# Completion tracking for the two-part load of the modulation weights `wt`, and the modulation matmuls that consume it

A Trainium2 kernel in raw Bass, reviewed for correctness before it was run.

## The reference

~~~python
import numpy as np
import jax
import jax.numpy as jnp
def _softmax(x, axis=-1):
    return jax.nn.softmax(x, axis=axis)
def _gelu(x):
    return jax.nn.gelu(x, approximate=True)
def _silu(x):
    return jax.nn.silu(x)
def _sigmoid(x):
    return jax.nn.sigmoid(x)
def _layernorm(x, axis=-1, eps=1e-05):
    m = jnp.mean(x, axis=axis, keepdims=True)
    v = jnp.var(x, axis=axis, keepdims=True)
    return (x - m) / jnp.sqrt(v + eps)
def _scatter_add(tgt, idx, src, axis=0):
    return tgt.at[idx].add(src)
def _segment_sum(src, seg, n):
    return jax.ops.segment_sum(src, seg, n)
kernel_name = 'mk_cond_seq_d2_seqx_r4_11c476'
def setup_inputs(seed: int=0):
    np.random.seed(seed)
    _w = jnp.asarray
    def _rec_inputs():
        import jax
        import jax.numpy as jnp
        _rk = jax.random.key(seed)
        x = 1.648e-05 + 1 * jax.random.normal(jax.random.fold_in(_rk, 1), (64, 64, 256), jnp.float32)
        _lenS = 64 - jax.random.randint(jax.random.fold_in(_rk, 7), (64,), 0, max(1, 64 // 4) + 1, jnp.int32)
        _lenS2 = 64 - jax.random.randint(jax.random.fold_in(_rk, 8), (64,), 0, max(1, 64 // 4) + 1, jnp.int32)
        cond_1024 = 0.00191187 + 0.999416 * jax.random.normal(jax.random.fold_in(_rk, 11), (64, 256), jnp.float32)
        _validS = jnp.arange(64)[None, :] < _lenS[:, None]
        _validS2 = jnp.arange(64)[None, :] < _lenS2[:, None]
        _causal = jnp.tril(jnp.ones((64, 64), dtype=bool))
        mask_BxSxSx11_ik0 = jnp.where(jnp.ones((64, 64, 64, 11), dtype=bool), 0, 1).astype(jnp.int32)
        return (x, cond_1024, mask_BxSxSx11_ik0)
    x, cond_1024, mask_BxSxSx11_ik0 = _rec_inputs()
    def _L0_cond_setup():
        import jax, jax.numpy as jnp
        import numpy as np
        NONGT = 20
        H = 16
        NEG = -9000000000000000.0
        def _gat_attention(self_feat, cond_adj, label_bias, Wq, bq, Wk, bk, Wout, bout):
            B, N, F = self_feat.shape
            ng = min(NONGT, N)
            dh = F // H
            kv = self_feat[:, :ng]
            qh = (self_feat @ Wq.T + bq).reshape(B, N, H, dh)
            kh = (kv @ Wk.T + bk).reshape(B, ng, H, dh)
            aff = jnp.einsum('bnhd,bmhd->bnhm', qh, kh) * (1.0 / np.sqrt(dh))
            mask = cond_adj[:, :, None, :] > 0
            aff = jnp.where(mask, aff, NEG) + label_bias[:, :, None, :]
            w = jax.nn.softmax(aff, axis=-1)
            out_t = jnp.einsum('bnhm,bmf->bnhf', w, kv)
            out = jnp.einsum('bnhf,hgf->bnhg', out_t, Wout) + bout.reshape(H, F // H)
            return out.reshape(B, N, F)
        def _forward(v, q, adj, W_self, b_self, w_bias, b_bias, Wq, bq, Wk, bk, Wout, bout):
            adj_f = adj.astype(jnp.float32)
            exp_v = v
            row_zero = exp_v.sum(-1) == 0
            q_exp = jnp.where(row_zero[..., None], 0.0, q[:, None, :])
            vcq = jnp.concatenate([exp_v, q_exp], axis=-1)
            self_feat = vcq @ W_self.T + b_self
            output = self_feat
            for d in range(2):
                A = adj_f if d == 0 else jnp.swapaxes(adj_f, 1, 2)
                A = A[:, :, :NONGT, :]
                cond = A.sum(-1)
                vb = A @ w_bias + b_bias
                output = output + _gat_attention(self_feat, cond, vb, Wq[d], bq[d], Wk[d], bk[d], Wout[d], bout[d])
            rel = jax.nn.relu(output)
            return exp_v + rel
        key = jax.random.key(seed)
        ks = jax.random.split(key, 8)
        B, N, L, F, Q = (64, 36, 11, 256, 256)
        IN = F + Q
        s = 0.02
        return {'v': jax.random.normal(ks[0], (B, N, F), jnp.float32), 'q': jax.random.normal(ks[1], (B, Q), jnp.float32), 'adj': jax.random.randint(ks[2], (B, N, N, L), 0, 2, jnp.int32), 'W_self': jax.random.normal(ks[3], (F, IN), jnp.float32) * s, 'b_self': jnp.zeros((F,), jnp.float32), 'w_bias': jax.random.normal(ks[4], (L,), jnp.float32) * s, 'b_bias': jnp.zeros((), jnp.float32), 'Wq': jax.random.normal(ks[5], (2, F, F), jnp.float32) * s, 'bq': jnp.zeros((2, F), jnp.float32), 'Wk': jax.random.normal(ks[6], (2, F, F), jnp.float32) * s, 'bk': jnp.zeros((2, F), jnp.float32), 'Wout': jax.random.normal(ks[7], (2, H, F // H, F), jnp.float32) * s, 'bout': jnp.zeros((2, F), jnp.float32)}
    _L0_cond_all = _L0_cond_setup()
    _L0_cond_in = {k: v for k, v in _L0_cond_all.items() if k in ('W_self', 'b_self', 'w_bias', 'b_bias', 'Wq', 'bq', 'Wk', 'bk', 'Wout', 'bout')}
    del _L0_cond_all
    def _L1_cond_setup():
        import jax, jax.numpy as jnp
        import numpy as np
        D = 256
        H = 16
        HD = D // H
        MLP = 4 * D
        def _lin(key, fin, fout):
            k1, k2 = jax.random.split(key)
            lim = 1.0 / np.sqrt(fin)
            W = jax.random.uniform(k1, (fin, fout), minval=-lim, maxval=lim, dtype=jnp.float32)
            b = jax.random.uniform(k2, (fout,), minval=-lim, maxval=lim, dtype=jnp.float32)
            return (W, b)
        def layernorm(x, g, b, eps=1e-05):
            mu = jnp.mean(x, axis=-1, keepdims=True)
            var = jnp.var(x, axis=-1, keepdims=True)
            return (x - mu) * jax.lax.rsqrt(var + eps) * g + b
        def attention(h, Wqkv, bqkv, Wproj, bproj):
            B, L, _ = h.shape
            qkv = (h @ Wqkv + bqkv).reshape(B, L, 3, H, HD)
            q, k, v = jnp.moveaxis(qkv, 2, 0)
            scale = HD ** (-0.5)
            attn = jnp.einsum('blhd,bmhd->bhlm', q, k) * scale
            attn = jax.nn.softmax(attn, axis=-1)
            out = jnp.einsum('bhlm,bmhd->blhd', attn, v).reshape(B, L, D)
            return out @ Wproj + bproj
        key = jax.random.key(seed)
        ks = jax.random.split(key, 10)
        x = jax.random.normal(ks[0], (4, 512, D), dtype=jnp.float32)
        time_emb = jax.random.normal(ks[1], (4, D), dtype=jnp.float32)
        Wqkv, bqkv = _lin(ks[2], D, 3 * D)
        Wproj, bproj = _lin(ks[3], D, D)
        W1, b1 = _lin(ks[4], D, MLP)
        W2, b2 = _lin(ks[5], MLP, D)
        Wt, bt = _lin(ks[6], D, 6 * D)
        g1 = jnp.ones((D,), jnp.float32)
        be1 = jnp.zeros((D,), jnp.float32)
        g2 = jnp.ones((D,), jnp.float32)
        be2 = jnp.zeros((D,), jnp.float32)
        return {'x': x, 'time_emb': time_emb, 'Wqkv': Wqkv, 'bqkv': bqkv, 'Wproj': Wproj, 'bproj': bproj, 'W1': W1, 'b1': b1, 'W2': W2, 'b2': b2, 'Wt': Wt, 'bt': bt, 'g1': g1, 'be1': be1, 'g2': g2, 'be2': be2}
    _L1_cond_all = _L1_cond_setup()
    _L1_cond_in = {k: v for k, v in _L1_cond_all.items() if k in ('Wqkv', 'bqkv', 'Wproj', 'bproj', 'W1', 'b1', 'W2', 'b2', 'Wt', 'bt', 'g1', 'be1', 'g2', 'be2')}
    del _L1_cond_all
    return {'x': x, 'cond_1024': cond_1024, 'mask_BxSxSx11_ik0': mask_BxSxSx11_ik0, 'L0_cond_W_self': _L0_cond_in['W_self'], 'L0_cond_b_self': _L0_cond_in['b_self'], 'L0_cond_w_bias': _L0_cond_in['w_bias'], 'L0_cond_b_bias': _L0_cond_in['b_bias'], 'L0_cond_Wq': _L0_cond_in['Wq'], 'L0_cond_bq': _L0_cond_in['bq'], 'L0_cond_Wk': _L0_cond_in['Wk'], 'L0_cond_bk': _L0_cond_in['bk'], 'L0_cond_Wout': _L0_cond_in['Wout'], 'L0_cond_bout': _L0_cond_in['bout'], 'L1_cond_Wqkv': _L1_cond_in['Wqkv'], 'L1_cond_bqkv': _L1_cond_in['bqkv'], 'L1_cond_Wproj': _L1_cond_in['Wproj'], 'L1_cond_bproj': _L1_cond_in['bproj'], 'L1_cond_W1': _L1_cond_in['W1'], 'L1_cond_b1': _L1_cond_in['b1'], 'L1_cond_W2': _L1_cond_in['W2'], 'L1_cond_b2': _L1_cond_in['b2'], 'L1_cond_Wt': _L1_cond_in['Wt'], 'L1_cond_bt': _L1_cond_in['bt'], 'L1_cond_g1': _L1_cond_in['g1'], 'L1_cond_be1': _L1_cond_in['be1'], 'L1_cond_g2': _L1_cond_in['g2'], 'L1_cond_be2': _L1_cond_in['be2']}
def reference(x, cond_1024, mask_BxSxSx11_ik0, L0_cond_W_self, L0_cond_b_self, L0_cond_w_bias, L0_cond_b_bias, L0_cond_Wq, L0_cond_bq, L0_cond_Wk, L0_cond_bk, L0_cond_Wout, L0_cond_bout, L1_cond_Wqkv, L1_cond_bqkv, L1_cond_Wproj, L1_cond_bproj, L1_cond_W1, L1_cond_b1, L1_cond_W2, L1_cond_b2, L1_cond_Wt, L1_cond_bt, L1_cond_g1, L1_cond_be1, L1_cond_g2, L1_cond_be2):
    import jax
    import jax.numpy as jnp
    def _L0_cond_ref(v, q, adj, W_self, b_self, w_bias, b_bias, Wq, bq, Wk, bk, Wout, bout):
        import jax, jax.numpy as jnp
        import numpy as np
        NONGT = 20
        H = 16
        NEG = -9000000000000000.0
        def _gat_attention(self_feat, cond_adj, label_bias, Wq, bq, Wk, bk, Wout, bout):
            B, N, F = self_feat.shape
            ng = min(NONGT, N)
            dh = F // H
            kv = self_feat[:, :ng]
            qh = (self_feat @ Wq.T + bq).reshape(B, N, H, dh)
            kh = (kv @ Wk.T + bk).reshape(B, ng, H, dh)
            aff = jnp.einsum('bnhd,bmhd->bnhm', qh, kh) * (1.0 / np.sqrt(dh))
            mask = cond_adj[:, :, None, :] > 0
            aff = jnp.where(mask, aff, NEG) + label_bias[:, :, None, :]
            w = jax.nn.softmax(aff, axis=-1)
            out_t = jnp.einsum('bnhm,bmf->bnhf', w, kv)
            out = jnp.einsum('bnhf,hgf->bnhg', out_t, Wout) + bout.reshape(H, F // H)
            return out.reshape(B, N, F)
        def _forward(v, q, adj, W_self, b_self, w_bias, b_bias, Wq, bq, Wk, bk, Wout, bout):
            adj_f = adj.astype(jnp.float32)
            exp_v = v
            row_zero = exp_v.sum(-1) == 0
            q_exp = jnp.where(row_zero[..., None], 0.0, q[:, None, :])
            vcq = jnp.concatenate([exp_v, q_exp], axis=-1)
            self_feat = vcq @ W_self.T + b_self
            output = self_feat
            for d in range(2):
                A = adj_f if d == 0 else jnp.swapaxes(adj_f, 1, 2)
                A = A[:, :, :NONGT, :]
                cond = A.sum(-1)
                vb = A @ w_bias + b_bias
                output = output + _gat_attention(self_feat, cond, vb, Wq[d], bq[d], Wk[d], bk[d], Wout[d], bout[d])
            rel = jax.nn.relu(output)
            return exp_v + rel
        return _forward(v, q, adj, W_self, b_self, w_bias, b_bias, Wq, bq, Wk, bk, Wout, bout)
    def _L1_cond_ref(x, time_emb, Wqkv, bqkv, Wproj, bproj, W1, b1, W2, b2, Wt, bt, g1, be1, g2, be2):
        import jax, jax.numpy as jnp
        import numpy as np
        D = 256
        H = 16
        HD = D // H
        MLP = 4 * D
        def _lin(key, fin, fout):
            k1, k2 = jax.random.split(key)
            lim = 1.0 / np.sqrt(fin)
            W = jax.random.uniform(k1, (fin, fout), minval=-lim, maxval=lim, dtype=jnp.float32)
            b = jax.random.uniform(k2, (fout,), minval=-lim, maxval=lim, dtype=jnp.float32)
            return (W, b)
        def layernorm(x, g, b, eps=1e-05):
            mu = jnp.mean(x, axis=-1, keepdims=True)
            var = jnp.var(x, axis=-1, keepdims=True)
            return (x - mu) * jax.lax.rsqrt(var + eps) * g + b
        def attention(h, Wqkv, bqkv, Wproj, bproj):
            B, L, _ = h.shape
            qkv = (h @ Wqkv + bqkv).reshape(B, L, 3, H, HD)
            q, k, v = jnp.moveaxis(qkv, 2, 0)
            scale = HD ** (-0.5)
            attn = jnp.einsum('blhd,bmhd->bhlm', q, k) * scale
            attn = jax.nn.softmax(attn, axis=-1)
            out = jnp.einsum('bhlm,bmhd->blhd', attn, v).reshape(B, L, D)
            return out @ Wproj + bproj
        tp = (jax.nn.silu(time_emb) @ Wt + bt)[:, None, :]
        shift_msa, scale_msa, gate_msa, shift_mlp, scale_mlp, gate_mlp = jnp.split(tp, 6, axis=-1)
        h = layernorm(x, g1, be1)
        h = h * (1.0 + scale_msa) + shift_msa
        h = attention(h, Wqkv, bqkv, Wproj, bproj)
        x = x + gate_msa * h
        h = layernorm(x, g2, be2)
        h = h * (1.0 + scale_mlp) + shift_mlp
        h = jax.nn.gelu(h @ W1 + b1, approximate=False) @ W2 + b2
        x = x + gate_mlp * h
        return x
    x = _L0_cond_ref(x, cond_1024, mask_BxSxSx11_ik0, L0_cond_W_self, L0_cond_b_self, L0_cond_w_bias, L0_cond_b_bias, L0_cond_Wq, L0_cond_bq, L0_cond_Wk, L0_cond_bk, L0_cond_Wout, L0_cond_bout)
    x = _L1_cond_ref(x, cond_1024, L1_cond_Wqkv, L1_cond_bqkv, L1_cond_Wproj, L1_cond_bproj, L1_cond_W1, L1_cond_b1, L1_cond_W2, L1_cond_b2, L1_cond_Wt, L1_cond_bt, L1_cond_g1, L1_cond_be1, L1_cond_g2, L1_cond_be2)
    return x
_drawn_inputs = setup_inputs
def setup_inputs(seed=0):
    import zlib
    import numpy as np
    out = dict(_drawn_inputs(seed))
    spreads = {'L0_cond_b_self': (0.0, 0.1),
     'L0_cond_bq': (0.0, 0.1),
     'L0_cond_bk': (0.0, 0.1),
     'L0_cond_bout': (0.0, 0.1),
     'L1_cond_g1': (1.0, 0.6),
     'L1_cond_be1': (0.0, 0.712),
     'L1_cond_g2': (1.0, 0.6),
     'L1_cond_be2': (0.0, 0.8)}
    factors = {'L1_cond_bqkv': 8.0,
     'L1_cond_bproj': 4.682,
     'L1_cond_b1': 8.0,
     'L1_cond_b2': 8.0,
     'L1_cond_bt': 5.127}
    for name, (base, spread) in spreads.items():
        noise = np.random.default_rng([zlib.crc32(name.encode()), seed]).standard_normal(out[name].shape)
        drawn = base * np.exp(spread * noise) if base else spread * noise
        out[name] = jnp.asarray(drawn.astype(out[name].dtype))
    for name, factor in factors.items():
        out[name] = (out[name] * factor).astype(out[name].dtype)
    return out
~~~

## The kernel before

This version failed with a semaphore race:

~~~text
SemaphoreRace: PE (I-812) waits for semaphore $108 d_t >= 16, which can be met by SP (I-64) (incremented it to 16) and also by SP (I-67) (incremented it to 32): on hardware the wait may pass after either.
~~~

Parts that the change does not touch are left out, as marked.

~~~python
from contextlib import ExitStack
import numpy as np
import concourse.bass as bass
import concourse.mybir as mybir
F32 = mybir.dt.float32
F32R = mybir.dt.float32r
I32 = mybir.dt.int32
ALU = mybir.AluOpType
ACT = mybir.ActivationFunctionType
AX = mybir.AxisListType
NB = 64
N = 64
T = NB * N
M = 20
L = 11
GB = 4
GT = GB * N
NG = NB // GB
NT = 2 * NG
NEG = -9000000000000000.0
EPS = 1e-05
VEC = {}
# ... lines 23 to 27 left out
NV = _at
ROWS = ("bself", "bo0", "bo1", "btg1", "bproj", "btg2", "b2")
HP = 32
VE = 4 * 17
TERMS = ((0, 0), (0, 1), (1, 0))
def build(nc, xT, x, adj, condT, wSx_in, wSq_in, wL0, wT, wA, wM1, wM2, vecs, rows, ident_in, out):
    def dram(name, shape):
        t = nc.dram_tensor(name, shape, F32)
        return t.ap() if hasattr(t, "ap") else t
    qb_mem = dram("qb_mem", [NB, 256])
    gate_mem = dram("gate_mem", [NB, 1024])
    ctx = ExitStack()
    with ctx:
        def sem(name):
            return ctx.enter_context(nc.semaphore(name))
        def sems(name, n):
            return [sem(f"{name}{i}") for i in range(n)]
        PS = ctx.enter_context(nc.psum_tensor("PS", [128, 8, 512], F32))
        def sb(name, shape, dt=F32, on=ctx):
            return on.enter_context(nc.sbuf_tensor(name, shape, dt))
        vec = sb("vec", [128, NV])
        ident = sb("ident", [128, 128])
        half = sb("half", [128, 2])
        mA1, mB1, mA2, mB2 = (sb(n, [128, 2, 64]) for n in ("mA1", "mB1", "mA2", "mB2"))
        bqs = sb("bqs", [128, 6])
        X = sb("X", [128, NT, 256])
        wQ = sb("wQ", [128, 2176])
        st = [sb(f"st{i}", [128, 6]) for i in range(2)]
        mv = [sb(f"mv{i}", [128, 2, 2]) for i in range(2)]
        rs = [sb(f"rs{i}", [128, 2]) for i in range(2)]
        wAr = sb("wAr", [128, 2, 2, 1024], F32R)
        xn = [sb(f"xn{i}", [128, 2, 256]) for i in range(2)]
        hf = [sb(f"hf{i}", [128, 2, GT]) for i in range(2)]
        h = [sb(f"h{i}", [128, 2, 2, GT], F32R) for i in range(2)]
        mx1 = [sb(f"mx1{i}", [128, 16]) for i in range(2)]
        rec1 = [sb(f"rec1{i}", [128, 16]) for i in range(2)]
        with ExitStack() as on:
            Kd1 = [sb(f"Kd1{i}", [128, 2, GB, 128], on=on) for i in range(2)]
            sb("gap2", [128, 2048], on=on)
            with ExitStack() as ga:
                Kd0 = [sb(f"Kd0{i}", [128, 4, GB, 80], on=ga) for i in range(2)]
                Q0 = [sb(f"Q0{i}", [128, 2, 2, GT], on=ga) for i in range(2)]
                sft = [sb(f"sft{i}", [128, 2, 256], on=ga) for i in range(4)]
                Vd0 = [sb(f"Vd0{i}", [128, GB, 8, VE], on=ga) for i in range(2)]
                t0 = [sb(f"t0{i}", [128, 4, 8, HP], on=ga) for i in range(2)]
                PT0 = [sb(f"PT0{i}", [128, 2, 512], on=ga) for i in range(2)]
                o0 = [sb(f"o0{i}", [128, 2, 2, 128], on=ga) for i in range(2)]
                u0 = [sb(f"u0{i}", [128, 256], on=ga) for i in range(2)]
                nz = [sb(f"nz{i}", [128, 1], on=ga) for i in range(2)]
                mx0 = [sb(f"mx0{i}", [128, 32], on=ga) for i in range(2)]
                rec0 = [sb(f"rec0{i}", [128, 2, 16], on=ga) for i in range(2)]
                vb = [sb(f"vb{i}", [128, 40], on=ga) for i in range(2)]
                cd = [sb(f"cd{i}", [128, 40], on=ga) for i in range(2)]
                bias = [[sb(f"bias{g}{i}", [128, 2, 40], on=ga) for i in range(2)] for g in range(2)]
                wSx = sb("wSx", [128, 2, 257], on=ga)
                xs = [sb(f"xs{i}", [128, 2, GT], on=ga) for i in range(3)]
                qbt = sb("qbt", [128, 2, 256], on=ga)
                wG = sb("wG", [128, 2, 1024], on=ga)
                boB = sb("boB", [128, 256], on=ga)
                ad = sb("ad", [128, 2, 440], I32, on=ga)
                adf = sb("adf", [128, 2, 440], on=ga)
                tmp = [sb(f"tmp{i}", [128, 40, L], on=ga) for i in range(2)]
                sfT = sb("sfT", [128, 2, 2, GT], on=ga)
                Kr = sb("Kr", [128, 2, 4, 80], on=ga)
                wqr = sb("wqr", [128, 2, 2, 512], F32R, on=ga)
                sfr = sb("sfr", [128, 2, 2, GT], F32R, on=ga)
            with ExitStack() as sa:
                E1 = [sb(f"E1{i}", [128, 16, N], on=sa) for i in range(2)]
                PT1 = [sb(f"PT1{i}", [128, 8, 128], on=sa) for i in range(2)]
                sb("gap0", [128, 512], on=sa)
                w1r = sb("w1r", [128, 2, 2, 1024], F32R, on=sa)
                w2r = sb("w2r", [128, 2, 8, 256], F32R, on=sa)
                with ExitStack() as wst:
                    wms = sb("wms", [128, 4096], on=wst)
                g2 = [sb("g20", [128, 2, 8, GT], F32R, on=sa)]
                sb("gap1", [128, 400], on=sa)
                k1 = [sb(f"k1{i}", [128, 2, GT], on=sa) for i in range(2)]
                q1 = [sb(f"q1{i}", [128, 2, GT], on=sa) for i in range(2)]
                o1 = [sb(f"o1{i}", [128, 256], on=sa) for i in range(2)]
                oTf = sb("oTf", [128, 2, GT], on=sa)
                oT = sb("oT", [128, 2, 2, GT], F32R, on=sa)
                gt = [sb(f"gt{i}", [128, 2, 512], on=sa) for i in range(2)]
                y1 = sb("y1", [128, 2, 256], on=sa)
                y2 = [sb(f"y2{i}", [128, 256], on=sa) for i in range(2)]
                g32 = [sb(f"g32{i}", [128, 2, GT], on=sa) for i in range(2)]
                gtm = [sb(f"gtm{i}", [128, 2, 512], on=sa) for i in range(2)]
        with ExitStack() as on:
            g2.append(sb("g21", [128, 2, 8, GT], F32R, on=on))
        wqs = wQ[:, 0:1024].rearrange("p (j n) -> p j n", j=2)
        wAs = wQ[:, 0:2048].rearrange("p (j n) -> p j n", j=2)
        Vd1 = [wQ[:, 1088 * i:1088 * i + 1088].rearrange("p (b k e) -> p b k e", b=GB, k=8) for i in range(2)]
        wm1 = wms[:, 0:2048].rearrange("p (j n) -> p j n", j=2)
        wm2 = wms[:, 2048:4096].rearrange("p (j n) -> p j n", j=8)
        Xw = X[:, :, :].rearrange("p t f -> p (t f)")
        wt = Xw[:, 5120:8192].rearrange("p (j n) -> p j n", j=2)
        wSq = Xw[:, 4608:5120].rearrange("p (j n) -> p j n", j=2)
        cT = Xw[:, 4352:4480].rearrange("p (j b) -> p j b", j=2)
        cE = Xw[:, 4480:4608].rearrange("p (j b) -> p j b", j=2)
        rowB = Xw[0:64, 3328:4352]
        gS = Xw[0:64, 2304:3328]
        qS = Xw[0:64, 2048:2304]
        TP = Xw[:, 1536:2048].rearrange("p (c b) -> p c b", c=8)
        boT = Xw[:, 1024:1536]
        qbs = Xw[:, 0:1024].rearrange("p (g i f) -> p g i f", g=2, i=2)
        d_c, d_sq, d_sx, d_vec, d_gk, d_gv, d_gq, d_id, d_t, d_rows, d_qbm, d_gm, d_out = (
            sem(n) for n in ("d_c", "d_sq", "d_sx", "d_vec", "d_gk", "d_gv", "d_gq", "d_id", "d_t", "d_rows",
                             "d_qbm", "d_gm", "d_out"))
        d_ad = sem("d_ad")
        d_q, d_m1, d_m2 = (sems(n, 4) for n in ("d_q", "d_m1", "d_m2"))
        d_qb = sem("d_qb")
        d_x, d_xt, d_kd0, d_kd1, d_gt, d_gtm = (
            sems(n, k) for n, k in (("d_x", 3), ("d_xt", 2), ("d_kd0", 2), ("d_kd1", 2),
                                    ("d_gt", 2), ("d_gtm", 2)))
        s_qbm, s_qd, s_mod, s_gatem, s_self, s_tsf, s_K, s_V, s_Q, s_S, s_T, s_O = (
            sem(n) for n in ("s_qbm", "s_qd", "s_mod", "s_gatem", "s_self", "s_tsf", "s_K", "s_V", "s_Q", "s_S", "s_T", "s_O"))
        s_th, s_K1, s_Q1, s_V1, s_S1, s_T1, s_O1, s_R1, s_pj, s_m1, s_m2 = (
            sem(n) for n in ("s_th", "s_K1", "s_Q1", "s_V1", "s_S1", "s_T1", "s_O1", "s_R1", "s_pj", "s_m1", "s_m2"))
        s_warm, s_setup, s_wql, s_bo, s_si, s_silu, s_tp, s_ab, s_gs, s_qs = (
            sem(n) for n in ("s_warm", "s_setup", "s_wql", "s_bo", "s_si", "s_silu", "s_tp", "s_ab", "s_gs", "s_qs"))
        s_nz, s_sf, s_l2, s_l3, s_l4, s_bias, s_sb, s_mx, s_kr, s_rec, s_o, s_x1 = (
            sem(n) for n in ("s_nz", "s_sf", "s_l2", "s_l3", "s_l4", "s_bias", "s_sb", "s_mx", "s_kr", "s_rec", "s_o",
                             "s_x1"))
        s_bs, s_ba, s_be, s_xn, s_k1, s_m1x, s_d1, s_rc1, s_o1, s_y, s_gh, s_gl, s_y2 = (
            sem(n) for n in ("s_bs", "s_ba", "s_be", "s_xn", "s_k1", "s_m1x", "s_d1", "s_rc1", "s_o1", "s_y", "s_gh",
                             "s_gl", "s_y2"))
        s_ce, s_q4, s_wqh, s_adf, s_sfT, s_v0, s_q0, s_p, s_pt, s_wah, s_w1h, s_w2h = (
            sem(n) for n in ("s_ce", "s_q4", "s_wqh", "s_adf", "s_sfT", "s_v0", "s_q0", "s_p", "s_pt", "s_wah", "s_w1h", "s_w2h"))
        s_v1d = sem("s_v1d")
        s_hf, s_q1, s_v1, s_e1, s_pt1, s_ot, s_g = (
            sem(n) for n in ("s_hf", "s_q1", "s_v1", "s_e1", "s_pt1", "s_ot", "s_g"))
        s_half, s_sfh, s_sfl, s_zk, s_zv, s_vo, s_zk1, s_zv1, s_vo1, s_l1, s_sub, s_oa, s_us, s_u, s_wal, s_w1l, s_w2l = (
            sem(n) for n in ("s_half", "s_sfh", "s_sfl", "s_zk", "s_zv", "s_vo", "s_zk1", "s_zv1", "s_vo1", "s_l1", "s_sub", "s_oa", "s_us",
                             "s_u", "s_wal", "s_w1l", "s_w2l"))
        s_pw, s_hh, s_hl, s_xb, s_x2, s_oh, s_ol, s_xb2, s_x3 = (
            sem(n) for n in ("s_pw", "s_hh", "s_hl", "s_xb", "s_x2", "s_oh", "s_ol", "s_xb2", "s_x3"))
        def v(name, c=0, w=1):
            a = VEC[name][0] + c
            return vec[:, a:a + w]
        def spread(ap, n):
            return ap.unsqueeze(len(ap.shape)).to_broadcast([*ap.shape, n])
        xTv = xT.rearrange("(c p) t -> p c t", p=128)
        xv = x.rearrange("(t p) f -> p t f", p=128)
        outv = out.rearrange("(t p) f -> p t f", p=128)
        adjv = adj.rearrange("(i p) c -> p i c", p=128)
        block = ctx.enter_context(nc.Block())
        def values_bank(g):
            return 2 if g == NG - 1 else 3
        def outputs_bank(g, i, r):
            return 2 * r if g == NG - 1 and i else 4 + 2 * i + r
        def turned_outputs_bank(g):
            return 2 if g == NG - 2 else 1
        def projection_bank(g):
            return 3 if g in (NG - 4, NG - 3) else 0
        def bank(g, q):
            return (q if q < 2 else 2 + q) if g == 0 else 4 + (q + 2) % 4
        @block.sync
        def _(e):
            def load_x(g):
                e.dma_start(xs[g % 3][:, :, :], xTv[:, :, g * GT:(g + 1) * GT]).then_inc(d_x[g % 3], 16)
            def load_adj(g):
                e.dma_start(ad[:, :, :], adjv[:, 2 * g:2 * g + 2, :]).then_inc(d_ad, 16)
            def load_query(g):
                q4 = qb_mem[g * GB:(g + 1) * GB, :].rearrange("(i b) f -> b i f", b=2)
                for b in range(2):
                    e.dma_start(qbt[64 * b:64 * b + 64, :, :], q4[b].unsqueeze(0).to_broadcast([64, 2, 256])
                                ).then_inc(d_qb, 16)
            def load_gate(g):
                q4 = gate_mem[g * GB:(g + 1) * GB, 0:512].rearrange("(i b) f -> b i f", b=2)
                for b in range(2):
                    e.dma_start(gt[g % 2][64 * b:64 * b + 64, :, :], q4[b].unsqueeze(0).to_broadcast([64, 2, 512])
                                ).then_inc(d_gt[g % 2], 16)
            def load_gate_mlp(g):
                q4 = gate_mem[g * GB:(g + 1) * GB, 512:1024].rearrange("(i b) f -> b i f", b=2)
                for b in range(2):
                    e.dma_start(gtm[g % 2][64 * b:64 * b + 64, :, :], q4[b].unsqueeze(0).to_broadcast([64, 2, 512])
                                ).then_inc(d_gtm[g % 2], 16)
            def store(g):
                for t in (2 * g, 2 * g + 1):
                    e.wait_ge(s_x3, t + 1)
                    e.dma_start(outv[:, t, :], X[:, t, :]).then_inc(d_out, 16)
            def gat(s):
                if 1 <= s < NG - 2:
                    e.wait_ge(s_self, 2 * s)
                    load_x(s + 2)
                if 2 <= s < NG - 1:
                    e.wait_ge(s_sf, 2 * s + 2)
                    load_query(s + 1)
                if 2 <= s <= NG + 1:
                    g = s - 2
                    if g == 2:
                        e.wait_ge(s_bo, 2)
                    if g == 3:
                        e.wait_ge(s_ab, 8)
                    e.dma_start(X[:, 2 * g:2 * g + 2, :], xv[:, 2 * g:2 * g + 2, :]).then_inc(d_xt[g % 2], 16)
                if 2 <= s < NG:
                    e.wait_ge(s_adf, s)
                    load_adj(s)
                if 1 <= s <= NG:
                    g = s - 1
                    e.wait_ge(s_kr, g // 2 + 1)
                    if g >= 2:
                        e.wait_ge(s_S, 2 * (g - 1))
                    if g < 2:
                        e.wait_ge(s_zk, 2)
                    for k in range(8):
                        e.dma_start(Kd0[g % 2][16 * k:16 * k + 16, :, :, 20 * (k % 4):20 * (k % 4) + 20].rearrange(
                            "p c b m -> p (c b) m"), Kr[16 * k:16 * k + 16, g % 2, :, :].rearrange(
                                "p c (b m) -> p (c b) m", m=M)).then_inc(d_kd0[g % 2], 16)
                if s == 1:
                    e.wait_ge(s_adf, 1)
                    load_adj(1)
                if 3 <= s < 7:
                    k = s - 3
                    if k == 0:
                        e.wait_ge(s_wql, 1)
                    e.dma_start(wAs[:, :, k * 256:(k + 1) * 256], wA[:, :, k * 256:(k + 1) * 256]).then_inc(d_q[k], 16)
                if s == 3:
                    e.wait_ge(s_gs, 2)
                    e.dma_start(gate_mem, gS).then_inc(d_gm, 16)
                if s == 5:
                    e.wait_ge(d_gm, 16)
            def scatter(g):
                e.wait_ge(s_k1, g + 1)
                if g == 0:
                    e.wait_ge(s_zk1, 2)
                if g >= 2:
                    e.wait_ge(s_S1, 2 * (g - 1))
                for k in range(8):
                    e.dma_start(Kd1[g % 2][16 * k:16 * k + 16, :, :, 64 * (k % 2):64 * (k % 2) + 64].rearrange(
                        "p c b k -> p (c b) k"), k1[g % 2][16 * k:16 * k + 16, :, :].rearrange(
                            "p c (b k) -> p (c b) k", k=N)).then_inc(d_kd1[g % 2], 16)
            def att(s):
                if 5 <= s <= NG + 2:
                    e.wait_ge(s_x2, s - 4)
                    load_gate(s - 3)
                if s < NG:
                    scatter(s)
                if s == 2:
                    e.wait_ge(s_x1, NT)
                    load_gate(0)
                    load_gate(1)
                if 3 <= s < 7:
                    k = s - 3
                    e.dma_start(wm1[:, :, k * 256:(k + 1) * 256], wM1[:, :, k * 256:(k + 1) * 256]).then_inc(d_m1[k], 16)
                if 8 <= s < 12:
                    k = s - 8
                    e.dma_start(wm2[:, 2 * k:2 * k + 2, :], wM2[:, 2 * k:2 * k + 2, :]).then_inc(d_m2[k], 16)
                if s == 12 or s == 14:
                    load_gate_mlp(s // 2 - 6)
            def mlp(s):
                if s <= NG:
                    e.wait_ge(s_x3, 2 * (s - 2))
                    load_gate_mlp(s - 1)
                store(s - 2)
            e.dma_start(cT, condT.rearrange("(c p) b -> p c b", p=128)).then_inc(d_c, 16)
            e.dma_start(wSq, wSq_in).then_inc(d_sq, 16)
            load_x(0)
            e.dma_start(wSx[:, :, :], wSx_in).then_inc(d_sx, 16)
            e.dma_start(vec[:, :], vecs).then_inc(d_vec, 16)
            e.dma_start(ident[:, :], ident_in).then_inc(d_id, 16)
            load_x(1)
            e.dma_start(wG[:, :, 0:512], wL0[:, :, 512:1024]).then_inc(d_gk, 16)
            e.dma_start(wG[:, :, 512:1024], wL0[:, :, 1024:1536]).then_inc(d_gv, 16)
            e.dma_start(wqs, wL0[:, :, 0:512]).then_inc(d_gq, 16)
            load_adj(0)
            load_x(2)
            e.dma_start(wt[:, :, 0:768], wT[:, :, 0:768]).then_inc(d_t, 16)
            e.wait_ge(s_qs, 1)
            e.dma_start(qb_mem, qS).then_inc(d_qbm, 16)
            e.dma_start(wt[:, :, 768:1536], wT[:, :, 768:1536]).then_inc(d_t, 16)
            e.dma_start(rowB, rows[3:7, :].rearrange("k f -> (k f)").unsqueeze(0).to_broadcast([64, 1024])
                        ).then_inc(d_rows, 16)
            e.dma_start(boB[:, :], rows[0, :].unsqueeze(0).to_broadcast([128, 256])).then_inc(d_rows, 16)
            e.dma_start(boT, rows[1:3, :].rearrange("k f -> (k f)").unsqueeze(0).to_broadcast([128, 512])
                        ).then_inc(d_rows, 16)
            e.wait_ge(d_qbm, 16)
            load_query(2)
            for s in range(NG + 2):
                gat(s)
            scatter(0)
            for s in range(1, NG + 3):
                att(s)
            for g in range(2):
                e.wait_ge(s_x3, 2 * g + 2)
                load_gate_mlp(g + 2)
                store(g)
            store(2)
            for s in range(5, NG + 2):
                mlp(s)
            e.wait_ge(d_out, 16 * NT)
        @block.tensor
        def _(e):
            def turn(out, x):
                return e.transpose(out, x, ident[:, :])
            def product(out, weights, acts, n):
                for j in range(n):
                    for p, q in TERMS:
                        last = e.matmul(out, weights(p, j), acts(q, j), start=j == 0 and p + q == 0,
                                        stop=j == n - 1 and p == 1)
                return last
            def features(g, i):
                if i == 0:
                    e.wait_ge(d_x[g % 3], 16 * (g // 3 + 1))
                    if g == 0:
                        e.wait_ge(d_sx, 16)
                if g == 1:
                    e.wait_ge(s_sf, i + 1)
                elif g:
                    e.wait_ge(s_q0, 2 * (g - 2) + i + 1)
                for j in range(2):
                    a = e.matmul(PS[:, i, 0:257], xs[g % 3][:, j, i * 128:(i + 1) * 128], wSx[:, j, :], start=j == 0,
                                 stop=j == 1)
                a.then_inc(s_self, 1)
            def query_parts(g):
                for i in range(2):
                    for j in range(2):
                        for b in range(2):
                            k = GB * g + 2 * i + b
                            a = e.matmul(PS[64 * b:64 * b + 64, 4 + 2 * g + i, 0:256], spread(cT[:, j, k], N), wSq[:, j, :],
                                         start=j == 0, stop=j == 1)
                    a.then_inc(s_qd, 1)
            def all_query_parts():
                for j in range(2):
                    a = e.matmul(PS[0:64, 3, 0:256], cT[:, j, :], wSq[:, j, :], start=j == 0, stop=j == 1)
                a.then_inc(s_qbm, 1)
            def turn_features(g):
                e.wait_ge(s_sf, 2 * g + 2)
                if g == 0:
                    e.wait_ge(d_id, 16)
                else:
                    e.wait_ge(s_sfT, g)
                    e.wait_ge(s_kr, g // 2)
                for i in range(2):
                    for c in range(2):
                        a = turn(PS[:, 2, c * GT + i * 128:c * GT + (i + 1) * 128],
                                 sft[g % 4][:, i, c * 128:(c + 1) * 128])
                a.then_inc(s_tsf, 1)
            def keys(g):
                if g == 1:
                    e.wait_ge(d_gk, 16)
                e.wait_ge(s_sf, 2 * g + 2)
                e.wait_ge(s_sfT, g + 1)
                for dc in range(4):
                    for j in range(2):
                        a = e.matmul(PS[:, 1 + dc // 2, dc % 2 * 160:(dc % 2 + 1) * 160],
                                     wG[:, j, dc * 128:(dc + 1) * 128],
                                     sfT[:, j, :, :].rearrange("p g (b n) -> p (g b) n", n=N)[:, :, 0:M],
                                     start=j == 0, stop=j == 1)
                a.then_inc(s_K, 1)
            def values(g):
                if g == 0:
                    e.wait_ge(d_gv, 16)
                    e.wait_ge(s_qs, 1)
                else:
                    e.wait_ge(s_v0, g)
                if g == NG - 1:
                    e.wait_ge(s_kr, NG // 2)
                for b in range(GB):
                    for j in range(2):
                        for r in range(4):
                            a = e.matmul(PS[HP * r:HP * r + M, values_bank(g), b * 128:(b + 1) * 128], sfT[:, j, g % 2, b * N:b * N + M],
                                         wG[:, j, 512 + r * 128:512 + (r + 1) * 128], start=j == 0, stop=j == 1)
                a.then_inc(s_V, 1)
            def queries(g, d):
                if g == 0:
                    e.wait_ge(s_wql, 1)
                e.wait_ge(s_sfl, g + 1)
                if d and g % 2 == 0:
                    e.wait_ge(s_kr, g // 2 + 1)
                elif g < NG - 1:
                    e.wait_ge(s_sf, 2 * (g + 1) + d + 1)
                else:
                    e.wait_ge(s_q0, 2 * (g - 1) + d + 1)
                for c in range(2):
                    lo = d * 256 + c * 128
                    a = product(PS[:, d, c * GT:(c + 1) * GT], lambda p, j: wqr[:, p, j, lo:lo + 128],
                                lambda p, j: sfr[:, p, j, :], 2)
                a.then_inc(s_Q, 1)
            def scores(g, i):
                if i == 0:
                    e.wait_ge(s_q0, 2 * (g + 1))
                    e.wait_ge(d_kd0[g % 2], 128 * (g // 2 + 1))
                    if g:
                        e.wait_ge(s_o, 2 * g - 1)
                    else:
                        e.wait_ge(s_tp, 2)
                        e.wait_ge(s_gs, 1)
                else:
                    e.wait_ge(s_sb, 2 * g + 1)
                for d in range(2):
                    for c in range(2):
                        for b in range(2):
                            for r in range(2):
                                lo = d * 256 + c * 80
                                a = e.matmul(PS[64 * b:64 * b + 64, 4 + r, lo:lo + 80],
                                             Q0[g % 2][64 * r:64 * r + 64, d, c, (2 * i + b) * N:(2 * i + b + 1) * N],
                                             Kd0[g % 2][64 * r:64 * r + 64, 2 * d + c, 2 * i + b, :], start=True, stop=True)
                a.then_inc(s_S, 1)
            def weights_turned(g, i):
                e.wait_ge(s_p, 2 * g + i + 1)
                if i:
                    e.wait_ge(s_pt, 4 * g + 2)
                elif g:
                    e.wait_ge(s_o, 2 * g)
                p = t0[i][:, :, :, :].rearrange("p k h m -> p (k h m)")
                for r in range(2):
                    for c in range(4):
                        k = 4 * r + c
                        a = turn(PS[:, 6 + r, c * 128:(c + 1) * 128], p[:, k * 128:(k + 1) * 128])
                    a.then_inc(s_T, 1)
            def outputs(g, i):
                e.wait_ge(s_pt, 2 * (2 * g + i + 1))
                e.wait_ge(s_v0, g + 1)
                if g == 0:
                    e.wait_ge(s_vo, 4)
                if i == 0:
                    e.wait_ge(s_sb, 2 * g + 2)
                elif g == NG - 1:
                    e.wait_ge(s_k1, 2)
                    e.wait_ge(s_v1, 1)
                for r in range(2):
                    for c in range(4):
                        for b in range(2):
                            a = e.matmul(PS[64 * b:64 * b + 64, outputs_bank(g, i, r), c * VE:(c + 1) * VE],
                                         PT0[i][:, r, c * 128 + 64 * b:c * 128 + 64 * b + 64],
                                         Vd0[g % 2][:, 2 * i + b, 4 * r + c, :], start=True, stop=True)
                a.then_inc(s_O, 1)
            def modulation():
                e.wait_ge(d_t, 16)
                e.wait_ge(s_silu, 1)
                e.wait_ge(s_q4, 4)
                for k, m in enumerate((0, 1, 2, 3, 6, 7, 8, 9)):
                    if m == 6:
                        e.wait_ge(d_t, 32)
                    for j in range(2):
                        a = e.matmul(PS[:, 4, k * 64:(k + 1) * 64], wt[:, j, m * 128:(m + 1) * 128], cE[:, j, :],
                                     start=j == 0, stop=j == 1)
                a.then_inc(s_mod, 1)
                for k, m in enumerate((2, 5)):
                    for j in range(2):
                        a = e.matmul(PS[0:64, 5, k * 256:(k + 1) * 256], cE[:, j, :], wt[:, j, m * 256:(m + 1) * 256],
                                     start=j == 0, stop=j == 1)
                a.then_inc(s_gatem, 1)
            def gat(s):
                a = s - 2
                if s < NG:
                    features(s, 0)
                    features(s, 1)
                if s == 1:
                    all_query_parts()
                if s == NG:
                    values(s - 1)
                if 0 <= a < NG:
                    scores(a, 0)
                if 1 <= a <= NG:
                    outputs(a - 1, 1)
                if s % 2:
                    turn_features(s)
                if 1 <= s < NG:
                    values(s - 1)
                if s % 2:
                    keys(s)
                if 0 <= a < NG:
                    scores(a, 1)
                if 1 <= s <= NG:
                    queries(s - 1, 0)
                if s % 2 == 0 and s < NG:
                    turn_features(s)
                if s == NG:
                    queries(s - 1, 1)
                if 0 <= a < NG:
                    weights_turned(a, 0)
                if 1 <= s < NG:
                    queries(s - 1, 1)
                if s == NG:
                    turn_norm(1)
                if 0 <= a < NG:
                    outputs(a, 0)
                    weights_turned(a, 1)
                if s == 1:
                    modulation()
            def turn_norm(n):
                e.wait_ge(s_xn, 2 * n + 2)
                if n:
                    e.wait_ge(s_hf, n)
                    if n == NG + 2:
                        e.wait_ge(s_y, NG - 2)
                else:
                    e.wait_ge(s_v0, NG - 1)
                for i in range(2):
                    for c in range(2):
                        a = turn(PS[:, 3, c * GT + i * 128:c * GT + (i + 1) * 128], xn[n % 2][:, i, c * 128:(c + 1) * 128])
                a.then_inc(s_th, 1)
            def scores1(g, i):
                if i == 0:
                    e.wait_ge(s_q1, g + 1)
                    e.wait_ge(d_kd1[g % 2], 128 * (g // 2 + 1))
                    if g:
                        e.wait_ge(s_pt1, 2 * g)
                    else:
                        e.wait_ge(s_o, NT - 1)
                        e.wait_ge(s_pt, 4 * NG)
                else:
                    e.wait_ge(s_d1, 2 * g + 1)
                for c in range(2):
                    for b in range(2):
                        for r in range(4):
                            a = e.matmul(PS[64 * b:64 * b + 64, 4 + r, c * 128:(c + 1) * 128],
                                         q1[g % 2][32 * r:32 * r + 32, c, (2 * i + b) * N:(2 * i + b + 1) * N],
                                         Kd1[g % 2][32 * r:32 * r + 32, c, 2 * i + b, :], start=True, stop=True)
                a.then_inc(s_S1, 1)
            def keys1(g):
                e.wait_ge(s_hl, g + 1)
                if g == 0:
                    e.wait_ge(s_wal, 4)
                    e.wait_ge(s_q0, 2 * NG - 1)
                elif g >= 5:
                    e.wait_ge(s_y, g - 4)
                else:
                    e.wait_ge(s_k1, g)
                    if g == 2:
                        e.wait_ge(s_o, NT)
                for c in range(2):
                    a = product(PS[:, 0, c * GT:(c + 1) * GT],
                                lambda p, j: wAr[:, p, j, 256 + c * 128:256 + (c + 1) * 128],
                                lambda p, j: h[g % 2][:, p, j, :], 2)
                a.then_inc(s_K1, 1)
            def queries1(g):
                e.wait_ge(s_hl, g + 1)
                if g >= 3:
                    e.wait_ge(s_ot, g - 2)
                elif g:
                    e.wait_ge(s_q1, g)
                else:
                    e.wait_ge(s_q0, 2 * NG)
                for c in range(2):
                    a = product(PS[:, 1, c * GT:(c + 1) * GT], lambda p, j: wAr[:, p, j, c * 128:(c + 1) * 128],
                                lambda p, j: h[g % 2][:, p, j, :], 2)
                a.then_inc(s_Q1, 1)
            def values1(g):
                if g == 0:
                    e.wait_ge(s_v0, NG)
                elif g >= 2:
                    e.wait_ge(s_o1, 2 * (g - 1))
                else:
                    e.wait_ge(s_v1, 1)
                    e.wait_ge(s_o, NT)
                for i in range(2):
                    a = product(PS[:, 2, i * 256:(i + 1) * 256], lambda p, j: h[g % 2][:, p, j, i * 128:(i + 1) * 128],
                                lambda q, j: wAr[:, q, j, 768:1024], 2)
                a.then_inc(s_V1, 1)
            def weights_turned1(g, i):
                t = 2 * g + i
                e.wait_ge(s_e1, t + 1)
# ... lines 582 to 1139 left out
        def _(e):
# ... lines 1141 to 1218 left out
            def modulate(n):
                A, B = (mA1, mB1) if n < NG else (mA2, mB2)
# ... lines 1221 to 1525 left out
def kernel(**inputs):
# ... lines 1527 to 1558 left out
    arrays = {
        "xT": x.T, "x": x, "adj": adj2, "condT": a["cond_1024"].T,
        "wSx": chunks(wSx), "wSq": chunks(wS[256:512]), "wL0": chunks(wL0), "wT": chunks(a["L1_cond_Wt"]),
        "wA": chunks(wA), "wM1": chunks(a["L1_cond_W1"]), "wM2": chunks(a["L1_cond_W2"]),
        "vecs": np.concatenate(cols, axis=1), "rows": rows, "ident": np.eye(128, dtype=np.float32),
# ... lines 1564 to 1566 left out
    args = [nc.dram_tensor(k, w.shape, mybir.dt.from_np(w.dtype), kind="ExternalInput").ap() for k, w in arrays.items()]
    out = nc.dram_tensor("out_0", (T, 256), F32, kind="ExternalOutput").ap()
# ... lines 1569 to 1572 left out
~~~

## The change

The modulation weight `wt` reaches SBUF in two column halves, so that the first half can travel before the query-bias store and the second after it. The tensor engine should start the shift and scale products of the attention branch when columns 0 to 767 have landed, and take up the MLP columns only when 768 to 1535 have landed. Each half now reports its completion on its own semaphore, `d_t` for the first and a new `d_t2` for the second. This answers the reported race, in which one wait on `d_t` could be met by either transfer.

~~~diff
--- before.py
+++ after.py
@@ -152,8 +152,9 @@
                              "s_gl", "s_y2"))
         s_ce, s_q4, s_wqh, s_adf, s_sfT, s_v0, s_q0, s_p, s_pt, s_wah, s_w1h, s_w2h = (
             sem(n) for n in ("s_ce", "s_q4", "s_wqh", "s_adf", "s_sfT", "s_v0", "s_q0", "s_p", "s_pt", "s_wah", "s_w1h", "s_w2h"))
         s_v1d = sem("s_v1d")
+        d_t2 = sem("d_t2")
         s_hf, s_q1, s_v1, s_e1, s_pt1, s_ot, s_g = (
             sem(n) for n in ("s_hf", "s_q1", "s_v1", "s_e1", "s_pt1", "s_ot", "s_g"))
         s_half, s_sfh, s_sfl, s_zk, s_zv, s_vo, s_zk1, s_zv1, s_vo1, s_l1, s_sub, s_oa, s_us, s_u, s_wal, s_w1l, s_w2l = (
             sem(n) for n in ("s_half", "s_sfh", "s_sfl", "s_zk", "s_zv", "s_vo", "s_zk1", "s_zv1", "s_vo1", "s_l1", "s_sub", "s_oa", "s_us",
@@ -293,9 +294,9 @@
             load_x(2)
             e.dma_start(wt[:, :, 0:768], wT[:, :, 0:768]).then_inc(d_t, 16)
             e.wait_ge(s_qs, 1)
             e.dma_start(qb_mem, qS).then_inc(d_qbm, 16)
-            e.dma_start(wt[:, :, 768:1536], wT[:, :, 768:1536]).then_inc(d_t, 16)
+            e.dma_start(wt[:, :, 768:1536], wT[:, :, 768:1536]).then_inc(d_t2, 16)
             e.dma_start(rowB, rows[3:7, :].rearrange("k f -> (k f)").unsqueeze(0).to_broadcast([64, 1024])
                         ).then_inc(d_rows, 16)
             e.dma_start(boB[:, :], rows[0, :].unsqueeze(0).to_broadcast([128, 256])).then_inc(d_rows, 16)
             e.dma_start(boT, rows[1:3, :].rearrange("k f -> (k f)").unsqueeze(0).to_broadcast([128, 512])
@@ -457,9 +458,9 @@
                 e.wait_ge(s_silu, 1)
                 e.wait_ge(s_q4, 4)
                 for k, m in enumerate((0, 1, 2, 3, 6, 7, 8, 9)):
                     if m == 6:
-                        e.wait_ge(d_t, 32)
+                        e.wait_ge(d_t2, 16)
                     for j in range(2):
                         a = e.matmul(PS[:, 4, k * 64:(k + 1) * 64], wt[:, j, m * 128:(m + 1) * 128], cE[:, j, :],
                                      start=j == 0, stop=j == 1)
                 a.then_inc(s_mod, 1)
~~~

## The check

The check is the build for the chip, then a run in the instruction-level simulator with its race detector on. The run must end, and the outputs must be finite and agree with the reference within bounds. The ways it can end:

A. it passes
B. a data race: two accesses to the same memory (SBUF, PSUM or DRAM) that nothing orders, a PSUM bank conflict among them
C. a semaphore race: a wait that different increments can meet, or an increment or clear that is not ordered with a wait and can change what the wait sees
D. deadlock or hang: instructions wait on each other for ever, whether the build finds the cycle, the simulator stops, or the run times out
E. NaN or inf turns up in an output or on the way
F. wrong values: finite, but they differ from the reference by more than the check allows
G. a read of memory that was never written or still holds another tile's data, or an access out of bounds
H. the build refuses the kernel: no space, an operand or instruction that the hardware rules do not allow, or a check of the builder such as low-precision accumulation
I. the chip stops the program with an error

## The review, before the run

**The reported race.** Before, both halves added 16 to `d_t`, and nothing made the second transfer wait for the PE to pass `d_t >= 16`. The Trainium skill's DMA page says a completion is up to sixteen separate increments, so two transfers in flight on one semaphore can reach 16 between them with neither landed. Now `d_t` has one visible increment, from `wt[:, :, 0:768]`, and one visible wait, 16. `d_t2` likewise has one increment and one wait of 16. Neither wait can be met by another transfer.

**Columns against waits.** In the first loop, m = 0..3 reads columns 0:512, all in the first half. m = 6..9 reads 768:1280, after `e.wait_ge(d_t2, 16)`. The gate loop reads 512:768 for m = 2 and 1280:1536 for m = 5, and follows both waits in PE order. No column is read before its half has landed.

**Overlap in flight.** The second load may still be writing while the PE reads m = 0..3. Its bytes are 768:1536 and 2304:3072 of the flattened `wt`. The PE reads 0:512 and 1536:2048. The j = 1 read lies inside the hull of the write but shares no byte with it. Only a detector that compares bounding ranges would object. The `wAs` and `wm1` chunk loads use the same strided pattern.

**Deadlock.** SP issues the second half after `e.wait_ge(s_qs, 1)`. `s_qs` follows `all_query_parts()` in PE step 1, and `modulation()` comes at the end of that step. `values(0)` already needs `s_qs` earlier in the step. No visible cycle results. A leftover `d_t >= 32` in the hidden lines would hang, but the visible readers of `wt` are all in `modulation`.

**Reuse of the memory under `wt`.** `wt` is `Xw[:, 5120:8192]`, first overwritten by the `X` load of group 10 at step 12. SP has by then passed `e.wait_ge(s_gs, 2)` at step 3. If `s_gs` follows `s_gatem`, as its use implies, that is after every `wt` read and after both loads. `qS` is covered by the `d_qbm` wait and `gS` by the `d_gm` wait at step 5, before group 4 covers them at step 6.

**PSUM.** Modulation writes banks 4 and 5 after `s_q4 >= 4`, which covers the query parts in banks 4 to 7. `scores(0, 0)` reuses banks 4 and 5 after `s_tp >= 2` and `s_gs >= 1`. This is safe if the first `s_gs` increment marks the full evacuation of bank 5. The change does not alter it.

**Semaphore supply.** The declarations come to 145 with `d_t2`. `d_t` is the ninth and carried number 108, which suggests a range of 100 to 244, below 256.

**Other shared DMA semaphores.** `load_x(s + 2)` waits for `s_self >= 2*s`, so the previous user of that `d_x` slot has already waited. `d_kd0` and `d_kd1` take eight transfers, 128 per round, and the next round waits for the scores that consumed the last. `load_query(3)` waits for `s_sf >= 6`. `load_adj` waits on `s_adf`. `d_out` is waited for only in total.

**Least trusted place.** `d_rows` takes three transfers (`rowB`, `boB`, `boT`) back to back, and its waits are not shown. A wait of 48 is sound. A wait of 16 or 32 would be the fault just removed. The consumers of `d_xt` are also hidden. The earlier report names only one race and does not prove these clean.

**Numerics.** Operands, matmul order and accumulation flags are unchanged.

Chances: A 0.69, B 0.07, C 0.11, D 0.03, E 0.01, F 0.05, G 0.01, H 0.02, I 0.01.

Forecast: A.

## The result

The version passed the check. It also gave the right result on a Trainium2 chip.

## Why

The two versions differ in three places only: a new semaphore, the increment on the second `wt` load, and the wait before `m == 6`. The earlier version stopped with the semaphore race; this one passes the check. That comparison ties the reported race to the shared `d_t`.

**Why the race existed.** Both halves of `wt` added 16 to `d_t`. SP issued the second half after `e.wait_ge(s_qs, 1)`. On the PE, `all_query_parts()` comes early in step 1, `values(0)` with its own `e.wait_ge(s_qs, 1)` comes later, and `modulation()` comes last. So `s_qs` says nothing of the PE having passed `e.wait_ge(d_t, 16)`, and both transfers could be in flight when the PE reached it. The message names exactly this: the wait could be met at 16 or at 32.

**Why it is gone.** `d_t` now has one visible increment of 16 and one visible wait of 16. `d_t2` has the same, through `.then_inc(d_t2, 16)` and `e.wait_ge(d_t2, 16)`. No other visible transfer adds to either count. Two slips would have hung the PE, neither of them run: keeping `e.wait_ge(d_t, 32)`, which `d_t` could no longer reach, or writing `e.wait_ge(d_t2, 32)`.

**Each column has its wait.** In the first loop m = 0..3 reads columns 0:512 of the first half. m = 6..9 reads 768:1280, after the `d_t2` wait. The gate products read 512:768 and 1280:1536, after both waits in PE order. Moving the `d_t2` wait below the m = 6 product would have left that read unordered with the load (not run).

**Overlap while in flight.** While m = 0..3 runs, the second load may still write flattened columns 768:1536 and 2304:3072 of `wt`. The reads cover 0:512 and 1536:2048. They share no byte, and the detector reported nothing.

**No cycle.** SP stands at `e.wait_ge(s_qs, 1)` before it issues the second half. The PE passes its own `e.wait_ge(s_qs, 1)` in `values(0)` before it enters `modulation()` in step 1, so it does not stand at the `d_t2` wait while `s_qs` is still short of what SP waits for. The run ended.

**Reuse of the memory.** `wt` is `Xw[:, 5120:8192]`, which is tiles 20 to 31 of `X`. The first load over it is group 10, issued by SP in `gat(12)`. SP has passed `e.wait_ge(s_gs, 2)` in `gat(3)` by then. If `s_gs` follows `s_gatem`, which the code that increments it would show, every visible read of `wt` and both loads lie before that wait is passed.

**Accumulation banks.** `modulation` writes banks 4 and 5 after `e.wait_ge(s_q4, 4)`. `scores(0, 0)` takes them again after `e.wait_ge(s_tp, 2)` and `e.wait_ge(s_gs, 1)`. The change leaves this alone, and the run reported no conflict there.

**What stays open.** Three transfers share `d_rows`, and the values its waiters use are not visible. The detector's silence speaks for them; the printed lines alone do not. The earlier report names one race, so it does not say whether it was the only one; only the later pass says that none was reported. Whether the old version would have given wrong numbers on a chip was not run.

## On a chip

This version also gave the right result on a Trainium2 chip, but one run does not show every arrival order of the transfers. The Trainium skill's DMA page says that a transfer's increments arrive engine by engine and that two transfers in flight on one semaphore can fill a wait early; one semaphore per half removes that for `wt`. For `d_rows`, whose waits are not shown, the printed code alone does not settle the same point.

## The review in hindsight

The forecast was right. The deciding step was the count per semaphore, ending in "Neither wait can be met by another transfer", together with the matching of each column range to its wait, which covered the gate loop's 512:768 and 1280:1536 as well. The review also placed `all_query_parts()`, `values(0)` and `modulation()` in step order. That shows both why the `s_qs` wait did not hold the second load behind the PE's first wait on `d_t` and why the new wait closes no visible cycle.

The 0.11 for C fits what the review called its least trusted place, `d_rows`, whose waits it could not read, with the hidden consumers of `d_xt`; the run reported no race there. The remarks on `s_gs` were put as conditions, which is as far as the printed code allows.

## What to carry to other kernels

When a transfer is split in two and the consumer waits for the parts one after the other, give each part its own semaphore, or make the second issue wait until the consumer has passed the first wait. A wait for some other event between the two issues, as for `s_qs` here, does not by itself order the second transfer after the consumer's first wait; check whether that event can happen before the consumer has passed it. After splitting a semaphore, recount every wait on the old one, because a threshold that relied on the combined count can no longer be reached. Then match every range the consumer reads to the wait that covers it, later loops included.
